# A change to a kernel

A Trainium2 kernel in Tile. Each change is traced through the code before it is run; then its result is given, and at the end why.

## The inputs

The reference program's inputs, by name, type and shape:

~~~text
x: float32 [4, 1024, 256]
ctx_1024: float32 [4, 77, 256]
_lenS2: int32 [4]
L0_attn_ln_w: float32 [256]
L0_attn_ln_b: float32 [256]
L0_attn_Wq: float32 [256, 256]
L0_attn_Wk: float32 [256, 256]
L0_attn_Wv: float32 [256, 512]
L0_attn_conv_q: float32 [256, 4]
L0_attn_conv_k: float32 [256, 4]
L0_attn_conv_v: float32 [512, 4]
L0_attn_Wb: float32 [256, 4]
L0_attn_Wa: float32 [256, 4]
L0_attn_A_log: float32 [4]
L0_attn_dt_bias: float32 [4]
L0_attn_Wg: float32 [256, 512]
L0_attn_norm_w: float32 [128]
L0_attn_Wo: float32 [512, 256]
L0_xattn_Wq: float32 [256, 1024]
L0_xattn_Wk: float32 [256, 1024]
L0_xattn_Wv: float32 [256, 1024]
L0_xattn_Wo: float32 [1024, 256]
L0_xattn_q_norm_w: float32 [64]
L0_xattn_k_norm_w: float32 [64]
L0_ffn_router_w: float32 [8, 256]
L0_ffn_gate_w: float32 [8, 256, 512]
L0_ffn_gate_b: float32 [8, 512]
L0_ffn_up_w: float32 [8, 256, 512]
L0_ffn_up_b: float32 [8, 512]
L0_ffn_down_w: float32 [8, 512, 256]
L0_ffn_down_b: float32 [8, 256]
~~~

## The kernel

This version passes the check below. Parts that the changes do not touch are left out, as marked.

~~~python
# ... lines 1 to 4 stand in the diff
from concourse import mybir
from concourse._compat import with_exitstack
F32 = mybir.dt.float32
I32 = mybir.dt.int32
AF = mybir.ActivationFunctionType
ALU = mybir.AluOpType
AX = mybir.AxisListType
PSUM = bass.MemoryType.PSUM
P = 128
B, T, D = 4, 1024, 256
NS = T // P
KC = D // P
H, HK, HV = 4, 64, 128
DV = H * HV
NCH = (2 * D + DV) // P
NQK = 2 * D // P
KCONV = 4
HALO = KCONV - 1
XH, XD, SC = 16, 64, 77
XC = XH * XD // P
# ... lines 25 to 31 stand in the diff
EW = 2 * KC * FF + FC * D
B_G, B_U, B_D = 0, NE * FF, 2 * NE * FF
C_LNW, C_LNB = 0, KC
C_CONV = 2 * KC
C_XQ = C_CONV + NCH * KCONV
C_XK = C_XQ + 1
C_GB = C_XK + 1
C_UB = C_GB + NE * FC
# ... lines 40 to 68 stand in the diff
    narrow[:, N_HEAD : N_HEAD + 2] = k // XD == np.arange(2)
# ... lines 70 to 76 stand in the diff
    nc = tc.nc
    mm = nc.tensor.matmul
    def bc(ap, shape):
        return ap.to_broadcast(shape)
    const = ctx.enter_context(tc.tile_pool(name="const", bufs=1))
    keep = ctx.enter_context(tc.tile_pool(name="keep", bufs=1))
    ps_pool = ctx.enter_context(tc.tile_pool(name="ps", bufs=8, space=PSUM))
    def bank(name):
        return ps_pool.tile([P, 512], F32, tag="bank", name=name)
    sq = const.tile([P, NSQ, P], F32, name="sq")
    nc.sync.dma_start(out=sq, in_=a["consts"])
    nw = const.tile([P, NNARROW], F32, name="nw")
    nc.sync.dma_start(out=nw, in_=a["narrow"])
    cols = const.tile([P, NCOLS], F32, name="cols")
    nc.sync.dma_start(out=cols, in_=a["cols"])
    rows = const.tile([P, NROWS], F32, name="rows")
    nc.sync.dma_start(out=rows, in_=a["rows"])
    ident, le, gt, nge, ones = (sq[:, n, :] for n in (K_ID, K_LE, K_GT, K_NGE, K_ONE))
    rw = const.tile([P, KC, NE], F32, name="rw")
# ... lines 96 to 101 stand in the diff
        nc.sync.dma_start(out=xt, in_=a["x"][:, i * P : (i + 1) * P, :].rearrange("b p d -> p b d"))
        xs.append(xt)
    xg = tc.dram_tile([NROW, D], F32, name="xg")
    yg = tc.dram_tile([NT * P, D], F32, name="yg")
    bd = tc.dram_tile([2 * NE * FC, P], F32, name="bd")
    pbr = bank("pbr")
    nc.tensor.transpose(pbr[0 : 2 * NE * FC, 0:P], cols[:, C_GB:NCOLS], ident)
    br = const.tile([2 * NE * FC, P], F32, name="br")
    nc.vector.tensor_copy(br, pbr[0 : 2 * NE * FC, 0:P])
# ... lines 111 to 119 stand in the diff
    def rsqrt(pool, src, n, eps, scale, name):
        r = pool.tile([P, n], F32, tag=name, name=name, bufs=4)
        nc.vector.tensor_scalar(r, src, scale, eps, ALU.mult, ALU.add)
        nc.gpsimd.tensor_tensor(r, r, nhalf[:, :n], ALU.pow)
        return r
    def layernorm(pool, dst, src, name):
        st = pool.tile([P, 6], F32, tag=f"st{name}", name=f"st{name}", bufs=4)
        mv = pool.tile([P, 2], F32, tag=f"mv{name}", name=f"mv{name}", bufs=4)
        nc.vector.bn_stats(st, src)
        nc.vector.bn_aggr(mv, st)
        r = rsqrt(pool, mv[:, 1:2], 1, EPS, 1.0, f"rs{name}")
        nc.vector.tensor_scalar(dst, src, mv[:, 0:1], r, ALU.subtract, ALU.mult)
    def interleave(*gens):
        gens = list(gens)
        while gens:
            for g in list(gens):
                if next(g, gens) is gens:
                    gens.remove(g)
# ... lines 138 to 144 stand in the diff
    off = 0
    for name, n in (("L0_attn_Wq", D), ("L0_attn_Wk", D), ("L0_attn_Wv", DV)):
        nc.scalar.dma_start(
            out=wqkv[:, :, off : off + n], in_=a[name].rearrange("(c p) n -> p c n", p=P)
        )
        off += n
    nc.scalar.dma_start(out=wba, in_=a["wba"].rearrange("(c p) n -> p c n", p=P))
    wg = wp.tile([P, KC, DV], F32, name="wg")
# ... lines 153 to 158 stand in the diff
    state = []
    for b in range(B):
# ... lines 161 to 170 stand in the diff
            layernorm(slab, n, xs[i][:, b, :], "a")
            nrm.append(n)
        for c in range(KC):
            pt = bank("pt")
            for b in range(B):
                nc.tensor.transpose(
                    pt[:, b * P : (b + 1) * P], nrm[b][:, c * P : (c + 1) * P], ident
# ... lines 178 to 185 stand in the diff
                ALU.add,
            )
        pb = bank("pb")
        pba = pb[:, 0 : B * 2 * H].rearrange("p (b n) -> p b n", b=B)
        for b in range(B):
# ... lines 191 to 197 stand in the diff
                )
        yield
        def small(name):
            return slab.tile([P, B, H], F32, tag=name, name=name)
        beta, za, u, s, s2, p, g = (small(n) for n in ("beta", "za", "u", "s", "s2", "p", "g"))
        nc.scalar.activation(beta, pba[:, :, 0:H], AF.Exp, scale=-1.0)
        nc.vector.tensor_tensor(
            za,
            pba[:, :, H : 2 * H],
            bc(rows[:, R_DT : R_DT + H].unsqueeze(1), [P, B, H]),
            ALU.add,
        )
        nc.vector.tensor_scalar_add(beta, beta, 1.0)
        nc.vector.reciprocal(beta, beta)
        nc.vector.scalar_tensor_tensor(u, za, -1.0, za, ALU.mult, ALU.max)
        nc.scalar.activation(u, u, AF.Exp, scale=-1.0)
        nc.vector.tensor_scalar_add(s, u, 2.0)
        nc.vector.reciprocal(s, s)
# ... lines 216 to 223 left out
        nc.vector.tensor_tensor(g, g, bc(nega.unsqueeze(1), [P, B, H]), ALU.mult)
        nc.vector.tensor_scalar_max(g, g, -1e30)
        pd = bank("pd")
        for n, m in enumerate((le, gt, ones)):
            mm(
                pd[:, n * B * H : (n + 1) * B * H],
                lhsT=m,
                rhs=g.rearrange("p b h -> p (b h)"),
                start=True,
                stop=True,
            )
# ... lines 235 to 442 stand in the diff
        for r in range(2):
            mm(
                py[:, r * 2 * HV : (r + 1) * 2 * HV],
                lhsT=wt[:, r, :],
                rhs=state[b][:, r, :],
                start=False,
# ... lines 449 to 461 stand in the diff
            )
        for h in range(H):
            mm(
                po[:, h * HV : (h + 1) * HV],
                lhsT=bp[:, h, 1, :],
                rhs=y[:, h, :],
                start=False,
                stop=h == H - 1,
            )
        pst = bank("pst")
        for h in range(H):
# ... lines 473 to 493 stand in the diff
        osq = work("sqr", [P, H, HV], bufs=3)
# ... lines 495 to 568 stand in the diff
    kbd = xk.tile([P, XC, B, 2 * SC], F32, name="kbd")
    nc.gpsimd.memset(kbd, 0.0)
    vs = xk.tile([SC, B, XH * XD], F32, name="vs")
    ctx_scope = ExitStack()
    cp = ctx_scope.enter_context(tc.tile_pool(name="cp", bufs=2))
    cx = cp.tile([SC, B, D], F32, name="cx", bufs=1)
    nc.sync.dma_start(out=cx, in_=a["ctx_1024"].rearrange("b s d -> s b d"))
    leni = cp.tile([P, B], I32, name="leni", bufs=1)
# ... lines 577 to 580 left out
    nc.vector.tensor_scalar(alive, lens[:SC], nw[:SC, N_PART : N_PART + 1], None, ALU.is_gt)
    bias = xk.tile([P, B, SC], F32, name="bias")
    for b in range(B):
        nc.vector.tensor_scalar(
            bias[:, b, :], nw[:, N_POS : N_POS + SC], lens[:, b : b + 1], -1e9, ALU.is_ge, ALU.mult
        )
    wqk = xk.tile([P, 1], F32, name="wqk")
    nc.vector.tensor_tensor(wqk, cols[:, C_XQ : C_XQ + 1], cols[:, C_XK : C_XK + 1], ALU.mult)
    cT = cp.tile([P, KC, B * SC], F32, name="cT", bufs=1)
    for c in range(KC):
        pt = bank("pc")
        for b in range(B):
            nc.tensor.transpose(
                pt[:, b * SC : (b + 1) * SC], cx[:, b, c * P : (c + 1) * P], ident[:SC, :SC]
            )
        nc.vector.tensor_copy(cT[:, c, :], pt[:, 0 : B * SC])
    def context(b):
        def projected(w, j):
            ps = bank("pkv")
            for kc in range(KC):
                mm(
                    ps[:SC, :],
                    lhsT=cT[:, kc, b * SC : (b + 1) * SC],
                    rhs=w[:, kc, j * 512 : (j + 1) * 512],
                    start=kc == 0,
                    stop=kc == KC - 1,
                )
            return ps[:SC, :]
        for j in range(2):
            pv = projected(xwv, j)
            yield
            nc.scalar.copy(vs[:, b, j * 512 : (j + 1) * 512], pv)
        for j in range(2):
            pk = projected(xwk, j)
            yield
            pk3 = pk.rearrange("p (h d) -> p h d", d=XD)
            ksq = cp.tile([SC, XH // 2, XD], F32, tag="ksq", name="ksq")
            nc.scalar.activation(ksq, pk3, AF.Square)
            ks = cp.tile([SC, XH // 2], F32, tag="ks", name="ks")
            nc.vector.tensor_reduce(ks, ksq, AX.X, ALU.add)
            kr = cp.tile([SC, XH // 2], F32, tag="kr", name="kr")
            nc.vector.tensor_scalar(kr, ks, 1.0 / XD, EPS, ALU.mult, ALU.add)
            nc.gpsimd.tensor_tensor(kr, kr, nhalf[:SC, : XH // 2], ALU.pow)
            nc.gpsimd.tensor_scalar_mul(kr, kr, alive[:, b : b + 1])
            kn = cp.tile([SC, XH // 2, XD], F32, tag="kn", name="kn", bufs=4)
            nc.vector.tensor_tensor(kn, pk3, bc(kr.unsqueeze(2), [SC, XH // 2, XD]), ALU.mult)
            yield
            pt = bank("pkt")
            for c in range(4):
                nc.tensor.transpose(
                    pt[:, c * SC : (c + 1) * SC],
                    kn[:, 2 * c : 2 * c + 2, :].rearrange("p h d -> p (h d)"),
                    ident[:SC, :SC],
                )
            yield
            for q in range(2):
                r = slice(q * XD, (q + 1) * XD)
                nc.vector.tensor_scalar_mul(
                    kbd[r, 4 * j : 4 * j + 4, b, q * SC : (q + 1) * SC],
                    pt[r, 0 : 4 * SC].rearrange("p (c s) -> p c s", s=SC),
                    wqk[r],
                )
    interleave(*(context(b) for b in range(B)))
    ctx_scope.close()
    xkv_scope.close()
    xq = x_scope.enter_context(tc.tile_pool(name="xq", bufs=2))
    def queries(i, t):
        xT = xp.tile([P, KC, B * P], F32, tag="xT", name="xT", bufs=1)
        for c in range(KC):
            pt = bank("pxt")
            for b in range(B):
                nc.tensor.transpose(
                    pt[:, b * P : (b + 1) * P], xs[i][:, b, c * P : (c + 1) * P], ident
                )
            yield
            nc.scalar.copy(xT[:, c, :], pt)
        t["qT"] = qT = xq.tile([P, XC, B * P], F32, tag="qT", name="qT")
        pss = bank("pss")
        for c in range(XC):
            pp = bank("pq")
            for kc in range(KC):
                mm(
                    pp,
                    lhsT=xwq[:, kc, c * P : (c + 1) * P],
                    rhs=xT[:, kc, :],
                    start=kc == 0,
                    stop=kc == KC - 1,
                )
            yield
            nc.scalar.copy(qT[:, c, :], pp)
            qsq = xp.tile([P, B * P], F32, tag="qsq", name="qsq")
            nc.scalar.activation(qsq, pp, AF.Square)
            yield
            for b in range(B):
                mm(
                    pss[:, b * XH + 2 * c : b * XH + 2 * c + 2],
                    lhsT=qsq[:, b * P : (b + 1) * P],
                    rhs=nw[:, N_HEAD : N_HEAD + 2],
# ... lines 679 to 681 left out
        ss = xp.tile([P, B, XH], F32, tag="qss", name="qss")
        nc.vector.tensor_copy(ss.rearrange("p b h -> p (b h)"), pss[:, 0 : B * XH])
        t["ss"] = ss
    def attend(i, b, t):
        rq = rsqrt(xp, t["ss"][:, b, :], XH, XD * EPS, 1.0, "rq")
        sc = xq.tile([P, XH, SC], F32, tag="sc", name="sc", bufs=4)
        for c0, n in ((0, 3), (3, 3), (6, 2)):
            ps = bank("psc")
            for c in range(c0, c0 + n):
                mm(
                    ps[:, (c - c0) * 2 * SC : (c - c0 + 1) * 2 * SC],
# ... lines 693 to 697 left out
            yield
            nc.vector.tensor_tensor(
                sc[:, 2 * c0 : 2 * (c0 + n), :],
                ps[:, 0 : n * 2 * SC].rearrange("p (h s) -> p h s", s=SC),
                bc(rq[:, 2 * c0 : 2 * (c0 + n)].unsqueeze(2), [P, 2 * n, SC]),
                ALU.mult,
            )
        nc.gpsimd.tensor_tensor(sc, sc, bc(bias[:, b : b + 1, :], [P, XH, SC]), ALU.add)
        yield
        top = xp.tile([P, XH], F32, tag="top", name="top", bufs=4)
        nc.vector.tensor_reduce(top, sc, AX.X, ALU.max)
        nc.vector.tensor_tensor(sc, sc, bc(top.unsqueeze(2), [P, XH, SC]), ALU.subtract)
        nc.scalar.activation(sc, sc, AF.Exp)
        yield
        den = xp.tile([P, XH], F32, tag="den", name="den", bufs=4)
        nc.vector.tensor_reduce(den, sc, AX.X, ALU.add)
        nc.vector.reciprocal(den, den)
        nc.gpsimd.tensor_tensor(sc, sc, bc(den.unsqueeze(2), [P, XH, SC]), ALU.mult)
        yield
        oT = xp.tile([P, XC, P], F32, tag="oT", name="oT", bufs=4)
        for g in range(4):
            pt = bank("pat")
            for h in range(4):
                nc.tensor.transpose(pt[:SC, h * P : (h + 1) * P], sc[:, 4 * g + h, :], ident)
            yield
            aT = xp.tile([SC, 4, P], F32, tag="aT", name="aT", bufs=3)
            if g % 2:
                nc.scalar.copy(aT.rearrange("p h t -> p (h t)"), pt[:SC, :])
            else:
                nc.vector.tensor_copy(aT.rearrange("p h t -> p (h t)"), pt[:SC, :])
            po = bank("pav")
            for h in range(4):
                r = slice((h % 2) * XD, (h % 2 + 1) * XD)
                mm(
                    po[r, (h // 2) * P : (h // 2 + 1) * P],
                    lhsT=vs[:, b, (4 * g + h) * XD : (4 * g + h + 1) * XD],
# ... lines 734 to 737 left out
            yield
            nc.scalar.copy(oT[:, 2 * g : 2 * g + 2, :].rearrange("p c t -> p (c t)"), po[:, 0 : 2 * P])
        px = bank("pxo")
        for c in range(XC):
            mm(px[:, 0:D], lhsT=oT[:, c, :], rhs=xwo[:, c, :], start=c == 0, stop=c == XC - 1)
        yield
        x2 = xp.tile([P, D], F32, tag="x2", name="x2")
        nc.vector.tensor_tensor(x2, xs[i][:, b, :], px[:, 0:D], ALU.add)
        layernorm(xp, xs[i][:, b, :], x2, "c")
    t = [{} for _ in range(NS)]
    interleave(queries(0, t[0]))
    for i in range(NS):
        ahead = [queries(i + 1, t[i + 1])] if i + 1 < NS else []
        interleave(*ahead, *(attend(i, b, t[i]) for b in range(B)))
    x_scope.close()
    xw_scope.close()
    ek = ctx.enter_context(tc.tile_pool(name="ek", bufs=1))
    r_scope = ExitStack()
    rp = r_scope.enter_context(tc.tile_pool(name="rp", bufs=1, side="right"))
    wall = ek.tile([P, NE * EW], F32, name="wall")
    for e in range(NE):
        for off, n, w in ((0, "gate_w", FF), (KC * FF, "up_w", FF), (2 * KC * FF, "down_w", D)):
# ... lines 760 to 764 left out
    ball = ek.tile([P, B_D + NE * D], F32, name="ball")
    nc.scalar.dma_start(out=ball[:, 0:B_D].rearrange("p (n c) -> p n c", c=P), in_=bc(bd.rearrange("(o n) c -> o n c", o=1), [P, 2 * NE * FC, P]))
    nc.scalar.dma_start(out=ball[:, B_D:], in_=bc(a["L0_ffn_down_b"].rearrange("(o e) d -> o (e d)", o=1), [P, NE * D]))
    def tiles():
        def t(name, shape, dt=F32):
            return rp.tile(shape, dt, name=name)
        full = t("full", [P, NE, T * B // P])
        nt, upto = t("nt", [P, NE]), t("upto", [P, NE])
        steps = nw[:, N_STEP : N_STEP + T * B // P].unsqueeze(1)
        count = t("count", [P, NE])
        nc.vector.tensor_tensor(count, free, nw[:, N_FREE : N_FREE + NE], ALU.subtract)
        nc.vector.tensor_tensor(
            full, bc(count.unsqueeze(2), [P, NE, T * B // P]), bc(steps, [P, NE, T * B // P]), ALU.is_gt
        )
        nc.vector.tensor_reduce(nt, full, AX.X, ALU.add)
        sq8 = t("sq8", [P, NE, NE])
        lt = nw[:, N_LT : N_LT + NE * NE].rearrange("p (e j) -> p e j", e=NE)
        nc.vector.tensor_tensor(sq8, bc(nt.unsqueeze(1), [P, NE, NE]), lt, ALU.mult)
        nc.vector.tensor_reduce(upto, sq8, AX.X, ALU.add)
        nc.vector.tensor_tensor(upto, upto, nt, ALU.add)
        past = t("past", [P, NT, NE])
        number = bc(nw[:, N_STEP : N_STEP + NT].unsqueeze(2), [P, NT, NE])
# ... lines 787 to 789 left out
        ex_, row = t("tex", [P, NT]), t("trow", [P, NT])
# ... lines 791 to 816 left out
    at = ek.tile([P, NS, B, 2], F32, name="at")
# ... lines 818 to 820 left out
    def route(i):
        xT = rp.tile([P, KC, B * P], F32, tag="xT", name="xT3")
        for c in range(KC):
            pt = bank("pet")
# ... lines 825 to 829 left out
        pr = bank("pr")
# ... lines 831 to 840 left out
        pw = rp.tile([P, B, NE], F32, tag="pw", name="pw")
# ... lines 842 to 850 left out
        big, same = (rp.tile([P, B, NE, NE], F32, tag=n, name=n) for n in ("big", "same"))
# ... lines 852 to 872 left out
        both = sel[:, 2].rearrange("p b e -> p (b e)")
# ... lines 874 to 915 left out
    ep = ctx.enter_context(tc.tile_pool(name="ep", bufs=2))
    SP, PE, DVE = (mybir.EngineType.SP, mybir.EngineType.PE, mybir.EngineType.DVE)
# ... lines 918 to 926 left out
    def turned(j):
        t = st[j]
        pt = bank("pmx")
# ... lines 930 to 933 left out
    def hidden(j):
# ... lines 935 to 939 left out
        pg, pu = bank("pgt"), bank("pup")
        for ps, off in ((pg, 0), (pu, KC * FF)):
# ... lines 942 to 949 left out
        sg = ep.tile([P, FF], F32, tag="sg", name="sge", bufs=2)
# ... lines 951 to 955 left out
    def turn_h(j):
        t = st[j]
        pt = bank("pmh")
# ... lines 959 to 978 left out
        for step, ahead in ((fetch, 3), (hidden, 0), (turn_h, -1), (turned, 1), (down, -1)):
# ... lines 980 to 1016 left out
def _laid_out(inputs):
# ... lines 1018 to 1021 left out
    cols = np.concatenate(
        [
# ... lines 1024 to 1026 left out
            np.tile(g["L0_xattn_q_norm_w"], P // XD).reshape(P, 1),
            np.tile(g["L0_xattn_k_norm_w"], P // XD).reshape(P, 1),
# ... lines 1029 to 1033 left out
    row = np.concatenate([g["L0_attn_A_log"], g["L0_attn_dt_bias"], g["L0_attn_norm_w"]])
    arrays = {k: g[k] for k in _WHOLE}
    arrays["cols"] = cols
    arrays["rows"] = np.tile(row[None, :], (P, 1))
# ... lines 1038 to 1056 left out
~~~

## The check

Each version is built for the chip and then run in the instruction-level simulator with its race detector on. The run must end, and the outputs must be finite and agree with the reference within bounds. A version can fail by a data race, a semaphore race, a deadlock, NaN or inf, wrong values, a read of memory that it has not written, or a refusal by the build. The simulator fills memory that was never written with NaN and refuses most reads of bytes that still belong to an earlier tile. Tile gives a tile its slot at its first write; tiles of one tag take their slots in the order in which the code first writes them, while other ready work may be reordered; a deadlock over slots is found when the kernel is built.

## Change 1, to the kernel above

~~~diff
--- before.py
+++ after.py
@@ -1,4 +1,5 @@
 from contextlib import ExitStack
+from itertools import chain
 import numpy as np
 import concourse.bass as bass
 import concourse.tile as tile
@@ -25,7 +26,8 @@
 NE, FF = 8, 512
 FC = FF // P
 EPS = 1e-5
-LEVELS = (2, 4, 8, 16, 32, 64)
+Q = 32
+NQ = P // Q
 NT = (2 * B * T + NE * (P - 1)) // P
 STRIDE = B * T
 NROW = NE * STRIDE + NE * P
@@ -40,29 +42,23 @@
 NCOLS = C_UB + NE * FC
 R_ALOG, R_DT, R_NW = 0, H, 2 * H
 NROWS = 2 * H + HV
-K_ID, K_LE, K_GT, K_NGE, K_ONE, K_M1, K_M1T = range(7)
-K_LEV = 7
-NSQ = K_LEV + len(LEVELS)
+K_ID, K_LE, K_GT, K_NGE, K_ONE = range(5)
+NSQ = 5
 N_POS, N_PART, N_HEAD = 0, SC, SC + 1
 N_LT = N_HEAD + 2
 N_FREE = N_LT + NE * NE
 N_STEP = N_FREE + NE
-NNARROW = N_STEP + max(NT, B * T // P)
+N_UNIT = N_STEP + max(NT, B * T // P)
+NNARROW = N_UNIT + Q * Q // 2
 def _consts():
     k = np.arange(P)[:, None]
     c = np.arange(P)[None, :]
-    def level(m):
-        return (k // m == c // m + 1) & ((c // m) % 2 == 0)
     sq = np.zeros((NSQ, P, P), np.float32)
     sq[K_ID] = k == c
     sq[K_LE] = k <= c
     sq[K_GT] = k > c
     sq[K_NGE] = -1.0 * (c >= k)
     sq[K_ONE] = 1.0
-    sq[K_M1] = level(1)
-    sq[K_M1T] = level(1).T
-    for n, m in enumerate(LEVELS):
-        sq[K_LEV + n] = level(m)
     narrow = np.zeros((P, NNARROW), np.float32)
     narrow[:, N_POS : N_POS + SC] = np.arange(SC)
     narrow[:, N_PART] = np.arange(P)
@@ -70,7 +66,10 @@
     e = np.arange(NE)
     narrow[:, N_LT : N_LT + NE * NE] = (e[None, :] < e[:, None]).reshape(-1)
     narrow[:, N_FREE : N_FREE + NE] = e * STRIDE - 1
-    narrow[:, N_STEP:] = np.arange(NNARROW - N_STEP) * P
+    narrow[:, N_STEP:N_UNIT] = np.arange(N_UNIT - N_STEP) * P
+    unit = np.eye(Q, dtype=np.float32).reshape(Q // 2, 2, Q)
+    narrow[: P // 2, N_UNIT:] = unit[:, 0].reshape(-1)
+    narrow[P // 2 :, N_UNIT:] = unit[:, 1].reshape(-1)
     return np.ascontiguousarray(sq.transpose(1, 0, 2)), narrow
 @with_exitstack
 def kernel_body(ctx: ExitStack, tc: tile.TileContext, a: dict, out: bass.AP):
@@ -96,6 +95,8 @@
     nc.scalar.dma_start(out=rw, in_=a["rwT"].rearrange("(c p) e -> p c e", p=P))
     nhalf = const.tile([P, XH], F32, name="nhalf")
     nc.gpsimd.memset(nhalf, -0.5)
+    phalf = const.tile([P, B], F32, name="phalf")
+    nc.gpsimd.memset(phalf, 0.5)
     xs = []
     for i in range(NS):
         xt = keep.tile([P, B, D], F32, tag=f"xs{i}", name=f"xs{i}")
@@ -111,9 +112,16 @@
     nc.sync.dma_start(out=bd, in_=br)
     zero = const.tile([P, 1, D], F32, name="zero")
     nc.gpsimd.memset(zero, 0.0)
+    ab = tc.dram_tile([2 * NQ * B * H, Q * Q], F32, name="ab")
+    ub = tc.dram_tile([2 * B * P, H * P], F32, name="ub")
+    for j in range(2):
+        nc.scalar.dma_start(
+            out=ub[j * B * P : (j + 1) * B * P, :].rearrange("(p r) (c d) -> p (r c) d", p=P, d=D),
+            in_=bc(zero, [P, B * H * P // D, D]),
+        )
     def clear(i):
         n = NROW // NS
-        nc.sync.dma_start(
+        nc.scalar.dma_start(
             out=xg[i * n : (i + 1) * n, :].rearrange("(p r) d -> p r d", p=P),
             in_=bc(zero, [P, n // P, D]),
         )
@@ -138,7 +146,7 @@
     scan_scope, proj_scope = ExitStack(), ExitStack()
     wp = scan_scope.enter_context(tc.tile_pool(name="dw", bufs=1))
     wk = scan_scope.enter_context(tc.tile_pool(name="dwk", bufs=2))
-    slab = scan_scope.enter_context(tc.tile_pool(name="dslab", bufs=3))
+    slab = scan_scope.enter_context(tc.tile_pool(name="dslab", bufs=2))
     pj = proj_scope.enter_context(tc.tile_pool(name="pj", bufs=1, side="right"))
     wqkv = pj.tile([P, KC, NCH * P], F32, name="wqkv")
     wba = pj.tile([P, KC, 2 * H], F32, name="wba")
@@ -153,6 +161,13 @@
     nc.scalar.dma_start(out=wg, in_=a["L0_attn_Wg"].rearrange("(c p) n -> p c n", p=P))
     wo = wp.tile([P, H, D], F32, name="wo")
     nc.scalar.dma_start(out=wo, in_=a["L0_attn_Wo"].rearrange("(h p) n -> p h n", p=P))
+    pnw = bank("pnw")
+    nc.tensor.transpose(pnw[:, 0:P], rows[:, R_NW : R_NW + HV], ident)
+    nwc = wp.tile([P, 1], F32, name="nwc")
+    nc.vector.tensor_scalar_mul(nwc, pnw[:, 0:1], HV**0.5)
+    nc.vector.tensor_scalar_mul(
+        wo.rearrange("p h n -> p (h n)"), wo.rearrange("p h n -> p (h n)"), nwc
+    )
     nega = pj.tile([P, H], F32, name="nega")
     nc.scalar.activation(nega, rows[:, R_ALOG : R_ALOG + H], AF.Exp)
     nc.vector.tensor_scalar(nega, nega, 1e30, -1.0, ALU.min, ALU.mult)
@@ -161,10 +176,35 @@
         s = wp.tile([P, 2, 2 * HV], F32, tag=f"state{b}", name=f"state{b}")
         nc.gpsimd.memset(s, 0.0)
         state.append(s)
-    halo = pj.tile([P, NCH, B, HALO], F32, name="halo")
-    nc.gpsimd.memset(halo, 0.0)
+    before = []
+    def convolve(dst, c, nT):
+        w0 = C_CONV + c * KCONV
+        for j in range(2):
+            pp = bank("pp")
+            for kc in range(KC):
+                mm(
+                    pp[:, 0 : 2 * (HALO + P)],
+                    lhsT=wqkv[:, kc, c * P : (c + 1) * P],
+                    rhs=nT[:, kc, 2 * j : 2 * j + 2, :].rearrange("p b t -> p (b t)"),
+                    start=kc == 0,
+                    stop=kc == KC - 1,
+                )
+            yield
+            pre = pp[:, 0 : 2 * (HALO + P)].rearrange("p (b t) -> p b t", b=2)
+            ch = dst[:, 2 * j : 2 * j + 2, :]
+            nc.scalar.activation(ch, pre[:, :, 0:P], AF.Identity, scale=cols[:, w0 : w0 + 1])
+            for n in range(1, KCONV):
+                nc.vector.scalar_tensor_tensor(
+                    ch, pre[:, :, n : n + P], cols[:, w0 + n : w0 + n + 1], ch, ALU.mult, ALU.add
+                )
+        nc.scalar.activation(dst, dst, AF.Silu)
     def project(i, made):
-        nT = slab.tile([P, KC, B * P], F32, tag="nT", name="nT")
+        nT = slab.tile([P, KC, B, HALO + P], F32, tag="nT", name="nT")
+        if i:
+            nc.gpsimd.tensor_copy(nT[:, :, :, 0:HALO], before[-1][:, :, :, P:])
+        else:
+            nc.gpsimd.memset(nT[:, :, :, 0:HALO], 0.0)
+        before.append(nT)
         nrm = []
         for b in range(B):
             n = pj.tile([P, D], F32, tag="nrm", name="nrm", bufs=4)
@@ -178,8 +218,8 @@
                 )
             yield
             nc.vector.tensor_scalar(
-                nT[:, c, :],
-                pt,
+                nT[:, c, :, HALO:],
+                pt.rearrange("p (b t) -> p b t", b=B),
                 cols[:, C_LNW + c : C_LNW + c + 1],
                 cols[:, C_LNB + c : C_LNB + c + 1],
                 ALU.mult,
@@ -191,7 +231,7 @@
             for kc in range(KC):
                 mm(
                     pba[:, b, :],
-                    lhsT=nT[:, kc, b * P : (b + 1) * P],
+                    lhsT=nT[:, kc, b, HALO:],
                     rhs=wba[:, kc, :],
                     start=kc == 0,
                     stop=kc == KC - 1,
@@ -235,208 +275,241 @@
         yield
         ex = slab.tile([P, 3, B, H], F32, tag="ex", name="ex")
         nc.scalar.activation(ex.rearrange("p n b h -> p (n b h)"), pd[:, 0 : 3 * B * H], AF.Exp)
-        nb, cw, cd = (small(n) for n in ("nb", "cw", "cd"))
-        nc.vector.tensor_scalar_mul(nb, beta, -1.0)
-        nc.vector.tensor_scalar_mul(cw, ex[:, 0], -1.0)
-        nc.vector.tensor_tensor(cd, ex[:, 1], beta, ALU.mult)
         el = slab.tile([P, B, 2], F32, tag="el", name="el")
         whole = ex[:, 2].rearrange("p b (r q) -> p b r q", q=2)
         for par in range(2):
             h0 = par * HK
             nc.vector.tensor_copy(el[h0 : h0 + HK], whole[h0 : h0 + HK, :, :, par])
-        chans = []
-        for c in range(NCH):
-            pp = bank("pp")
-            for kc in range(KC):
-                mm(
-                    pp,
-                    lhsT=wqkv[:, kc, c * P : (c + 1) * P],
-                    rhs=nT[:, kc, :],
-                    start=kc == 0,
-                    stop=kc == KC - 1,
-                )
-            yield
-            pre = pj.tile([P, B, HALO + P], F32, tag="pre", name="pre", bufs=2)
-            nc.gpsimd.tensor_copy(pre[:, :, 0:HALO], halo[:, c])
-            nc.scalar.copy(pre[:, :, HALO:], pp.rearrange("p (b t) -> p b t", b=B))
-            nc.gpsimd.tensor_copy(halo[:, c], pre[:, :, P : P + HALO])
-            ch = pj.tile([P, B, P], F32, tag=f"ch{c}", name="ch", bufs=2)
-            w0 = C_CONV + c * KCONV
-            nc.vector.tensor_scalar_mul(ch, pre[:, :, 0:P], cols[:, w0 : w0 + 1])
-            for j in range(1, KCONV):
-                nc.vector.scalar_tensor_tensor(
-                    ch, pre[:, :, j : j + P], cols[:, w0 + j : w0 + j + 1], ch, ALU.mult, ALU.add
-                )
-            nc.scalar.activation(ch, ch, AF.Silu)
-            chans.append(ch)
-        made.update(nT=nT, chans=chans, g=g, ex=ex, nb=nb, cw=cw, cd=cd, el=el)
+        qw = slab.tile([P, B, 2, H], F32, tag="qw", name="qw")
+        nc.vector.tensor_copy(qw[:, :, 0, :], ex[:, 0])
+        nc.vector.tensor_scalar_mul(qw[:, :, 1, :], ex[:, 0], -1.0)
+        kq = [slab.tile([P, 2, B, P], F32, tag=f"kq{r}", name="kq") for r in range(2)]
+        pss = bank("pss")
+        for r in range(2):
+            for n in range(2):
+                yield from convolve(kq[r][:, n], (1 - n) * 2 + r, nT)
+                sqr = wk.tile([P, B, P], F32, tag="sqr", name="sqr", bufs=3)
+                nc.scalar.activation(sqr, kq[r][:, n], AF.Square)
+                yield
+                for b in range(B):
+                    o = (n * B + b) * H + 2 * r
+                    mm(
+                        pss[:, o : o + 2],
+                        lhsT=sqr[:, b, :],
+                        rhs=nw[:, N_HEAD : N_HEAD + 2],
+                        start=True,
+                        stop=True,
+                    )
+        yield
+        eq, rk, ik, nb, cd = (small(n) for n in ("eq", "rk", "ik", "nb", "cd"))
+        both = pss[:, 0 : 2 * B * H].rearrange("p (n b h) -> p n b h", n=2, b=B)
+        nc.vector.tensor_scalar(eq, both[:, 1], 1e-6, EPS * HV * HK, ALU.add, ALU.mult)
+        nc.vector.tensor_scalar_add(ik, both[:, 0], 1e-6)
+        nc.vector.reciprocal(rk, ik)
+        nc.gpsimd.tensor_tensor(ik, ik, bc(phalf.unsqueeze(2), [P, B, H]), ALU.pow)
+        nc.vector.scalar_tensor_tensor(nb, beta, -1.0, rk, ALU.mult, ALU.mult)
+        nc.vector.scalar_tensor_tensor(cd, ex[:, 1], -1.0, nb, ALU.mult, ALU.mult)
+        made.update(nT=nT, kq=kq, g=g, nb=nb, cd=cd, ik=ik, eq=eq, el=el, qw=qw)
+    def values(made):
+        made["v"] = v = [slab.tile([P, B, P], F32, tag=f"v{c}", name="v") for c in range(H)]
+        for c in range(H):
+            yield from convolve(v[c], NQK + c, made["nT"])
     def work(name, shape, **kw):
         return wk.tile(shape, F32, tag=name, name=name, **kw)
-    def scale(dst, src, by, n):
-        nc.gpsimd.tensor_tensor(dst, src, bc(by.unsqueeze(2), [P, H, n]), ALU.mult)
-    def prepare(b, made, t):
-        g, ex, chans = made["g"], made["ex"], made["chans"]
-        pt = bank("ptok")
-        for c in range(NQK):
-            nc.tensor.transpose(pt[:, c * P : (c + 1) * P], chans[c][:, b, :], ident)
+    def prepare(i, b, made, t):
+        g, kq = made["g"], made["kq"]
         ee = work("ee", [P, H, 2, P])
         nc.gpsimd.tensor_tensor(
             ee[:, :, 1, :], bc(le.unsqueeze(1), [P, H, P]), bc(g[:, b, :].unsqueeze(2), [P, H, P]), ALU.mult
         )
         yield
-        pt3 = pt.rearrange("p (h d) -> p h d", d=HK)
-        sqr = work("sqr", [P, 2 * H, HK], bufs=3)
-        nc.scalar.activation(sqr, pt3, AF.Square)
-        ss = slab.tile([P, 2 * H], F32, tag="ss", name="ss", bufs=4)
-        nc.vector.tensor_reduce(ss, sqr, AX.X, ALU.add)
-        rr = rsqrt(slab, ss, 2 * H, 1e-6, 1.0, "rr")
-        nc.gpsimd.tensor_scalar_mul(rr[:, 0:H], rr[:, 0:H], HK**-0.5)
         pe = bank("pe")
         mm(pe, lhsT=gt, rhs=ee[:, :, 1, :], start=True, stop=True)
         nc.scalar.activation(ee[:, :, 0, :], pe.rearrange("p (h t) -> p h t", h=H), AF.Exp)
-        scale(ee[:, :, 0, :], ee[:, :, 0, :], made["nb"][:, b, :], P)
         nc.gpsimd.tensor_tensor(
             ee[:, :, 1, :], ee[:, :, 0, :], bc(nge.unsqueeze(1), [P, H, P]), ALU.mult
         )
         yield
-        qk = work("qk", [P, 2 * H, HK])
-        nc.vector.tensor_tensor(qk, pt3, bc(rr.unsqueeze(2), [P, 2 * H, HK]), ALU.mult)
-        t["kw"], t["kd"] = work("kw", [P, H, HK], bufs=4), work("kd", [P, H, HK], bufs=4)
-        qd = work("qd", [P, H, HK], bufs=3)
-        scale(qd, qk[:, :H], ex[:, 0, b, :], HK)
-        scale(t["kw"], qk[:, H:], made["cw"][:, b, :], HK)
-        scale(t["kd"], qk[:, H:], made["cd"][:, b, :], HK)
+        t["bp"] = bp = work("bp", [P, H, 2, P], bufs=6)
+        for par in range(2):
+            h0 = slice(par * HK, (par + 1) * HK)
+            pk = bank("pk")
+            for r in range(2):
+                mm(
+                    pk[:, r * 2 * P : (r + 1) * 2 * P],
+                    lhsT=kq[r][h0, 0, b, :],
+                    rhs=kq[r][h0, :, b, :],
+                    start=True,
+                    stop=True,
+                )
+            yield
+            for r in range(2):
+                h = 2 * r + par
+                nc.vector.scalar_tensor_tensor(
+                    bp[:, h],
+                    pk[:, r * 2 * P : (r + 1) * 2 * P].rearrange("p (n t) -> p n t", n=2),
+                    made["nb"][:, b, h : h + 1],
+                    ee[:, h],
+                    ALU.mult,
+                    ALU.mult,
+                )
+        for j in range(NQ):
+            r0 = ((i % 2) * NQ + j) * B * H + b * H
+            nc.sync.dma_start(
+                out=ab[r0 : r0 + H, :].rearrange("h (s t) -> s h t", s=Q),
+                in_=bp[j * Q : (j + 1) * Q, :, 0, j * Q : (j + 1) * Q],
+            )
+    def blocks(i, parts):
+        n = NQ * B * H
+        am = slab.tile([P, Q, Q], F32, tag="am", name="am", bufs=1)
+        for half in range(2):
+            nc.sync.dma_start(
+                out=am[half * n : (half + 1) * n].rearrange("p s t -> p (s t)"),
+                in_=ab[(i % 2) * n : (i % 2 + 1) * n, :],
+            )
+        ut = slab.tile([P, Q // 2, Q], F32, tag="ut", name="ut", bufs=1)
+        pr = slab.tile([P, Q // 2, Q], F32, tag="pr", name="pr", bufs=1)
+        nc.gpsimd.tensor_copy(ut.rearrange("p r t -> p (r t)"), nw[:, N_UNIT:])
+        yield
+        for k in range(Q - 1):
+            r, w = k // 2 + 1, Q - 1 - k
+            nc.vector.tensor_tensor(
+                pr[:, :r, :w],
+                bc(ut[:, :r, k : k + 1], [P, r, w]),
+                bc(am[:, k : k + 1, k + 1 :], [P, r, w]),
+                ALU.mult,
+            )
+            nc.vector.tensor_tensor(
+                ut[:, :r, k + 1 :], ut[:, :r, k + 1 :], pr[:, :r, :w], ALU.add
+            )
+            if k % 4 == 3:
+                yield
+        base = (i % 2) * B * P
+        whole = ub[base : base + B * P, :].rearrange(
+            "(b j r q) (h c) -> q j b h r c", b=B, j=NQ, q=2, h=H
+        )
+        for j in range(NQ):
+            for half in range(2):
+                p0 = half * n + j * B * H
+                for b in range(B):
+                    nc.sync.dma_start(
+                        out=whole[half, j, b, :, :, j * Q : (j + 1) * Q],
+                        in_=ut[p0 + b * H : p0 + (b + 1) * H],
+                    )
+        for b in range(B):
+            parts[b]["tt"] = tt = work("tt", [P, H, P], bufs=5)
+            nc.sync.dma_start(
+                out=tt.rearrange("p h t -> p (h t)"), in_=ub[base + b * P : base + (b + 1) * P, :]
+            )
+    def invert(t):
+        bp, tt = t["bp"], t["tt"]
+        pw = bank("pw")
+        for h in range(H):
+            nc.tensor.transpose(pw[:, h * P : (h + 1) * P], tt[:, h, :], ident)
+        yield
+        tr = work("tr", [P, H, P])
+        nc.scalar.copy(tr.rearrange("p h t -> p (h t)"), pw)
+        lo, hi = slice(0, Q), slice(Q, 2 * Q)
+        early, late = (slice(0, Q), slice(2 * Q, 3 * Q)), (slice(Q, 2 * Q), slice(3 * Q, P))
+        pl = bank("pl")
+        for h in range(H):
+            for e, l in zip(early, late):
+                mm(
+                    pl[l, h * Q : (h + 1) * Q],
+                    lhsT=bp[e, h, 0, l],
+                    rhs=tr[e, h, e],
+                    start=True,
+                    stop=True,
+                )
+        yield
+        p1 = work("p1", [P, H, P], bufs=3)
+        for n, l in enumerate(late):
+            (nc.scalar.copy if n else nc.vector.tensor_copy)(
+                p1[l, :, 0:Q], pl[l, 0 : H * Q].rearrange("p (h t) -> p h t", h=H)
+            )
+        pu = bank("pu")
+        for h in range(H):
+            for e, l in zip(early, late):
+                mm(
+                    pu[e, h * Q : (h + 1) * Q],
+                    lhsT=p1[l, h, 0:Q],
+                    rhs=tt[l, h, l],
+                    start=True,
+                    stop=True,
+                )
+            mm(pu[hi, h * Q : (h + 1) * Q], lhsT=tt[hi, h, hi], rhs=p1[hi, h, 0:Q], start=True, stop=True)
+        yield
+        pu3 = pu[:, 0 : H * Q].rearrange("p (h t) -> p h t", h=H)
+        nc.vector.tensor_copy(tr[hi, :, lo], pu3[hi])
+        for n, (e, l) in enumerate(zip(early, late)):
+            (nc.vector.tensor_copy if n else nc.scalar.copy)(tt[e, :, l], pu3[e])
+        e, l = slice(0, P // 2), slice(P // 2, P)
+        pl = bank("pl")
+        for h in range(H):
+            mm(pl[l, h * HK : (h + 1) * HK], lhsT=bp[e, h, 0, l], rhs=tr[e, h, e], start=True, stop=True)
+        yield
+        nc.vector.tensor_copy(p1[l, :, 0:HK], pl[l, 0 : H * HK].rearrange("p (h t) -> p h t", h=H))
+        pu = bank("pu")
+        for h in range(H):
+            mm(pu[e, h * HK : (h + 1) * HK], lhsT=p1[l, h, 0:HK], rhs=tt[l, h, l], start=True, stop=True)
+        yield
+        nc.vector.tensor_copy(tt[e, :, l], pu[e, 0 : H * HK].rearrange("p (h t) -> p h t", h=H))
+    def scan(i, b, made, t):
+        tt, bp, nT, kq = t["tt"], t["bp"], made["nT"], made["kq"]
+        pt = bank("ptok")
+        for n in range(2):
+            for r in range(2):
+                c = 2 * n + r
+                nc.tensor.transpose(pt[:, c * P : (c + 1) * P], kq[r][:, 1 - n, b, :], ident)
         pv = bank("pv")
         for c in range(H):
-            nc.tensor.transpose(pv[:, c * P : (c + 1) * P], chans[NQK + c][:, b, :], ident)
-        yield
-        t["vt"] = work("vt", [P, H, HV], bufs=4)
-        nc.scalar.copy(t["vt"].rearrange("p h v -> p (h v)"), pv)
-        pq = bank("pq")
-        for r in range(2):
-            for n, h0 in enumerate((H, 0)):
-                nc.tensor.transpose(
-                    pq[:, (2 * r + n) * P : (2 * r + n + 1) * P],
-                    qk[:, h0 + 2 * r : h0 + 2 * r + 2, :].rearrange("p h d -> p (h d)"),
-                    ident,
-                )
-        yield
-        kqT = work("kqT", [P, 2, 2, P])
-        nc.scalar.copy(kqT.rearrange("p r n t -> p (r n t)"), pq)
+            nc.tensor.transpose(pv[:, c * P : (c + 1) * P], made["v"][c][:, b, :], ident)
+        yield
+        qk = work("qk", [P, 2 * H, HK])
+        nc.vector.tensor_tensor(
+            qk,
+            pt.rearrange("p (h d) -> p h d", d=HK),
+            bc(made["qw"][:, b].rearrange("p n h -> p (n h)").unsqueeze(2), [P, 2 * H, HK]),
+            ALU.mult,
+        )
+        kd, vt = work("kd", [P, H, HK]), work("vt", [P, H, HV])
+        for h in range(H):
+            nc.scalar.activation(
+                kd[:, h], pt[:, (H + h) * HK : (H + h + 1) * HK], AF.Identity,
+                scale=made["cd"][:, b, h : h + 1],
+            )
+            nc.scalar.activation(
+                vt[:, h], pv[:, h * HV : (h + 1) * HV], AF.Identity,
+                scale=made["ik"][:, b, h : h + 1],
+            )
         pqd = bank("pqd")
         for r in range(2):
             nc.tensor.transpose(
                 pqd[:, r * P : (r + 1) * P],
-                qd[:, 2 * r : 2 * r + 2, :].rearrange("p h d -> p (h d)"),
+                qk[:, 2 * r : 2 * r + 2, :].rearrange("p h d -> p (h d)"),
                 ident,
             )
-        yield
-        t["qdT"] = work("qdT", [P, 2, P], bufs=4)
-        nc.scalar.copy(t["qdT"].rearrange("p r t -> p (r t)"), pqd[:, 0 : 2 * P])
-        t["bp"] = bp = work("bp", [P, H, 2, P], bufs=4)
-        for par in range(2):
-            h0 = par * HK
-            pk = bank("pk")
-            for r in range(2):
-                mm(
-                    pk[:, r * 2 * P : (r + 1) * 2 * P],
-                    lhsT=kqT[h0 : h0 + HK, r, 0, :],
-                    rhs=kqT[h0 : h0 + HK, r, :, :].rearrange("p n t -> p (n t)"),
-                    start=True,
-                    stop=True,
-                )
-            yield
-            nc.vector.tensor_tensor(
-                bp.rearrange("p (r q) n t -> p r q (n t)", q=2)[:, :, par, :],
-                pk.rearrange("p (r x) -> p r x", r=2),
-                ee.rearrange("p (r q) n t -> p r q (n t)", q=2)[:, :, par, :],
-                ALU.mult,
-            )
-    def invert(t):
-        bp = t["bp"]
-        pw = bank("pw")
-        for h in range(H):
-            nc.tensor.transpose(pw[:, h * P : (h + 1) * P], bp[:, h, 0, :], ident)
-        tr = work("tr", [P, H, P], bufs=4)
-        t["tt"] = tt = work("tt", [P, H, P], bufs=4)
-        ib = bc(ident.unsqueeze(1), [P, H, P])
-        m1, m1t = (bc(sq[:, n, :].unsqueeze(1), [P, H, P]) for n in (K_M1, K_M1T))
-        nc.gpsimd.tensor_tensor(tt, bp[:, :, 0, :], m1t, ALU.mult)
-        nc.gpsimd.tensor_tensor(tt, tt, ib, ALU.add)
-        yield
-        nc.vector.tensor_tensor(tr, pw.rearrange("p (h t) -> p h t", h=H), m1, ALU.mult)
-        nc.vector.tensor_tensor(tr, tr, ib, ALU.add)
-        for n, m in enumerate(LEVELS):
-            def half(x, k, m=m):
-                return x.rearrange("p h (j k m) -> p h j k m", k=2, m=m)[:, :, :, k, :]
-            pl = bank("pl")
-            for h in range(H):
-                mm(
-                    pl[:, h * HK : (h + 1) * HK],
-                    lhsT=bp[:, h, 0, :],
-                    rhs=half(tr, 0)[:, h],
-                    start=True,
-                    stop=True,
-                )
-            p1 = work("p1", [P, H, P], bufs=4)
-            nc.gpsimd.memset(half(p1, 1), 0.0)
-            yield
-            mask = half(sq[:, K_LEV + n : K_LEV + n + 1, :], 0)
-            nc.vector.tensor_tensor(
-                half(p1, 0),
-                pl[:, 0 : H * HK].rearrange("p (h j m) -> p h j m", h=H, m=m),
-                bc(mask, [P, H, HK // m, m]),
-                ALU.mult,
-            )
-            pu = bank("pu")
-            for h in range(H):
-                if m < P // 2:
-                    mm(
-                        pu[:, h * HK : (h + 1) * HK],
-                        lhsT=tt[:, h, :],
-                        rhs=half(p1, 0)[:, h],
-                        start=True,
-                        stop=True,
-                    )
-                mm(
-                    pu[:, (H + h) * HK : (H + h + 1) * HK],
-                    lhsT=p1[:, h, :],
-                    rhs=half(tt, 1)[:, h],
-                    start=True,
-                    stop=True,
-                )
-            yield
-            for k, x in ((0, tr), (1, tt)):
-                if k == 1 or m < P // 2:
-                    nc.vector.tensor_tensor(
-                        half(x, k),
-                        half(x, k),
-                        pu[:, k * H * HK : (k + 1) * H * HK].rearrange(
-                            "p (h j m) -> p h j m", h=H, m=m
-                        ),
-                        ALU.add,
-                    )
-    def scan(i, b, made, t):
-        tt, bp, nT = t["tt"], t["bp"], made["nT"]
         pwt = bank("pwt")
         for h in range(H):
             h0 = (h % 2) * HK
             mm(
                 pwt[h0 : h0 + HK, (h // 2) * P : (h // 2 + 1) * P],
-                lhsT=t["kw"][:, h, :],
+                lhsT=qk[:, H + h, :],
                 rhs=tt[:, h, :],
                 start=True,
                 stop=True,
             )
         yield
-        wt = work("qd", [P, 2, P], bufs=3)
+        qdT = work("qdT", [P, 2, P])
+        nc.scalar.copy(qdT.rearrange("p r t -> p (r t)"), pqd[:, 0 : 2 * P])
+        wt = work("wt", [P, 2, P])
         nc.scalar.copy(wt.rearrange("p r t -> p (r t)"), pwt[:, 0 : 2 * P])
         py = bank("py")
         for h in range(H):
             mm(
                 py[:, h * HV : (h + 1) * HV],
                 lhsT=tt[:, h, :],
-                rhs=t["vt"][:, h, :],
+                rhs=vt[:, h, :],
                 start=h == 0,
                 stop=False,
             )
@@ -449,13 +522,13 @@
                 stop=r == 1,
             )
         yield
-        y = work("p1", [P, H, HV], bufs=4)
+        y = work("y", [P, H, HV])
         nc.vector.tensor_copy(y.rearrange("p h v -> p (h v)"), py)
         po = bank("po")
         for r in range(2):
             mm(
                 po[:, r * 2 * HV : (r + 1) * 2 * HV],
-                lhsT=t["qdT"][:, r, :],
+                lhsT=qdT[:, r, :],
                 rhs=state[b][:, r, :],
                 start=r == 0,
                 stop=False,
@@ -473,21 +546,17 @@
             h0 = (h % 2) * HK
             mm(
                 pst[h0 : h0 + HK, (h // 2) * HV : (h // 2 + 1) * HV],
-                lhsT=t["kd"][:, h, :],
+                lhsT=kd[:, h, :],
                 rhs=y[:, h, :],
                 start=True,
                 stop=True,
             )
         for h in range(H):
             r, q = h // 2, h % 2
-            s = state[b][q * HK : (q + 1) * HK, r, q * HV : (q + 1) * HV]
+            rows_ = slice(q * HK, (q + 1) * HK)
+            s = state[b][rows_, r, q * HV : (q + 1) * HV]
             nc.vector.scalar_tensor_tensor(
-                s,
-                s,
-                made["el"][q * HK : (q + 1) * HK, b, r : r + 1],
-                pst[q * HK : (q + 1) * HK, r * HV : (r + 1) * HV],
-                ALU.mult,
-                ALU.add,
+                s, s, made["el"][rows_, b, r : r + 1], pst[rows_, r * HV : (r + 1) * HV], ALU.mult, ALU.add
             )
         yield
         po3 = po.rearrange("p (h v) -> p h v", h=H)
@@ -495,74 +564,76 @@
         nc.scalar.activation(osq, po3, AF.Square)
         so = slab.tile([P, H], F32, tag="so", name="so", bufs=4)
         nc.vector.tensor_reduce(so, osq, AX.X, ALU.add)
-        ro = rsqrt(slab, so, H, EPS, 1.0 / HV, "ro")
+        nc.vector.tensor_tensor(so, so, made["eq"][:, b, :], ALU.add)
+        nc.gpsimd.tensor_tensor(so, so, nhalf[:, :H], ALU.pow)
         yield
         pg = bank("pg")
         for kc in range(KC):
             mm(
                 pg,
-                lhsT=nT[:, kc, b * P : (b + 1) * P],
+                lhsT=nT[:, kc, b, HALO:],
                 rhs=wg[:, kc, :],
                 start=kc == 0,
                 stop=kc == KC - 1,
             )
         sg = work("sqr", [P, H, HV], bufs=3)
         nc.scalar.activation(sg, pg.rearrange("p (h v) -> p h v", h=H), AF.Silu)
-        nc.gpsimd.tensor_tensor(
-            sg, sg, bc(rows[:, R_NW : R_NW + HV].unsqueeze(1), [P, H, HV]), ALU.mult
-        )
-        og = work("tr", [P, H, HV], bufs=4)
-        nc.vector.tensor_tensor(og, po3, bc(ro.unsqueeze(2), [P, H, HV]), ALU.mult)
+        og = work("og", [P, H, HV])
+        nc.vector.tensor_tensor(og, po3, bc(so.unsqueeze(2), [P, H, HV]), ALU.mult)
         nc.gpsimd.tensor_tensor(og, og, sg, ALU.mult)
         yield
         pot = bank("pot")
         for h in range(H):
             nc.tensor.transpose(pot[:, h * P : (h + 1) * P], og[:, h, :], ident)
         yield
-        ot = work("tt", [P, H, P], bufs=4)
+        ot = work("ot", [P, H, P])
         nc.scalar.copy(ot.rearrange("p h t -> p (h t)"), pot)
         px = bank("px")
         for h in range(H):
             mm(px[:, 0:D], lhsT=ot[:, h, :], rhs=wo[:, h, :], start=h == 0, stop=h == H - 1)
         yield
-        x1 = work("qd", [P, D], bufs=3)
+        x1 = work("kd", [P, D])
         nc.vector.scalar_tensor_tensor(x1, xs[i][:, b, :], 2.0, px[:, 0:D], ALU.mult, ALU.add)
         layernorm(slab, xs[i][:, b, :], x1, "b")
     made = [{} for _ in range(NS)]
     parts = [[{} for _ in range(B)] for _ in range(NS)]
-    def ready(i, b):
-        while "chans" not in made[i]:
-            yield
-        yield from prepare(b, made[i], parts[i][b])
-    def turn(i, b):
-        if i >= 0:
-            yield from scan(i, b, made[i], parts[i][b])
-        if i + 1 < NS:
-            yield from ready(i + 1, b)
+    def scans(i, *batches):
+        return [scan(i, b, made[i], parts[i][b]) for b in batches]
+    def prepared(i):
+        gens = [prepare(i, b, made[i], parts[i][b]) for b in range(B)]
+        return [chain(*gens[n::2]) for n in range(2)]
+    def inverted(i):
+        gens = [invert(parts[i][b]) for b in range(B)]
+        return [chain(*gens[n::2]) for n in range(2)]
     interleave(project(0, made[0]))
-    interleave(*(ready(0, b) for b in (0, 1)))
+    interleave(*prepared(0))
+    interleave(blocks(0, parts[0]), values(made[0]))
     for i in range(NS):
         clear(i)
-        ahead = [project(i + 1, made[i + 1])] if i + 1 < NS else []
-        interleave(*(invert(parts[i][b]) for b in (0, 1)), *(turn(i - 1, b) for b in (2, 3)), *ahead)
         if i + 1 == NS:
             break
-        interleave(*(invert(parts[i][b]) for b in (2, 3)), *(turn(i, b) for b in (0, 1)))
+        n = i + 1
+        interleave(*inverted(i), project(n, made[n]))
+        interleave(*prepared(n), *scans(i, 0, 1))
+        interleave(blocks(n, parts[n]), *scans(i, 2, 3), values(made[n]))
     proj_scope.close()
     xw_scope, xkv_scope = ExitStack(), ExitStack()
-    xw = xw_scope.enter_context(tc.tile_pool(name="xw", bufs=1, side="right"))
     xkv = xkv_scope.enter_context(tc.tile_pool(name="xkv", bufs=1, side="right"))
+    xwk = xkv.tile([P, KC, XH * XD], F32, name="xwk")
+    xwv = xkv.tile([P, KC, XH * XD], F32, name="xwv")
+    def xload(w, n):
+        nc.sync.dma_start(out=w, in_=a[f"L0_xattn_{n}"].rearrange("(c p) n -> p c n", p=P))
+    xload(xwk, "Wk")
+    xload(xwv, "Wv")
+    interleave(*inverted(i))
+    interleave(*scans(i, 0, 1))
+    interleave(*scans(i, 2, 3))
+    scan_scope.close()
+    xw = xw_scope.enter_context(tc.tile_pool(name="xw", bufs=1))
     xwq = xw.tile([P, KC, XH * XD], F32, name="xwq")
     xwo = xw.tile([P, XC, D], F32, name="xwo")
-    xwk = xkv.tile([P, KC, XH * XD], F32, name="xwk")
-    xwv = xkv.tile([P, KC, XH * XD], F32, name="xwv")
-    for w, n in ((xwk, "Wk"), (xwv, "Wv"), (xwq, "Wq"), (xwo, "Wo")):
-        nc.sync.dma_start(
-            out=w, in_=a[f"L0_xattn_{n}"].rearrange("(c p) n -> p c n", p=P)
-        )
-    interleave(*(invert(parts[i][b]) for b in (2, 3)), *(turn(i, b) for b in (0, 1)))
-    interleave(*(turn(i, b) for b in (2, 3)))
-    scan_scope.close()
+    xload(xwq, "Wq")
+    xload(xwo, "Wo")
     x_scope = ExitStack()
     xk = x_scope.enter_context(tc.tile_pool(name="xk", bufs=1))
     xp = x_scope.enter_context(tc.tile_pool(name="xp", bufs=2))
~~~

### Trace

**Step 1. The hunks in order.**
- Imports and constants: `chain` is imported. `LEVELS` and the mask squares go, so `NSQ = 5`. `Q = 32`, `NQ = 4`. `nw` gains 512 columns at `N_UNIT`.
- Setup: `phalf`, DRAM tiles `ab` [128, 1024] and `ub` [1024, 512], zero fills of `ub`. `clear` moves to the scalar queue.
- Pools: `slab` goes from 3 to 2 bufs. `wo` is scaled by `nwc` through bank `pnw`.
- `project`: `halo` is replaced by three extra columns in `nT`. `convolve` is new; `kq0/kq1`, `qw`, `eq`, `rk`, `ik` and bank `pss` appear. `values` makes `v0..v3`.
- `prepare`: `bp` has 6 bufs, and its diagonal blocks go to `ab`.
- `blocks`: `am`, `ut`, `pr` (1 buf each), `ub`, and `tt` (5 bufs).
- `invert`: 32-wide and then 64-wide merges.
- `scan`: new tags `wt`, `y`, `og`, `ot`; normalisation is folded into `so`.
- Driver: new interleaving; `xw` moves left after `scan_scope.close()`.

**Step 2. Is every new constant well shaped?** N_STEP is 77+1+2+64+8 = 152. NT is 9208//128 = 71, so N_UNIT = 223 and NNARROW = 735. `unit[:, 0]` is [16, 32], 512 values, which fits `nw[:, N_UNIT:]`. Partitions 0-63 hold even identity rows and 64-127 odd ones. `N_STEP:N_UNIT` keeps its 71 values.

**Step 3. Halo.** For i = 0 a memset covers columns 0:3. Otherwise `before[-1][:, :, :, P:]` is columns 128..130, tokens 125..127, read before `before.append(nT)`. Projection has no bias, so a zero halo gives zero as before. Each `pp` matmul has N = 2*131 = 262, below 512. Taps n = 0..3 multiply `pre[n : n+P]`, as in the old code.

**Step 4. Scaling algebra.** `kq[r][:, 0]` comes from channel 2+r (k) and `[:, 1]` from r (q); `pss` uses n = 0 for k, and `eq` reads `both[:, 1]`, which is q. With `nb = -beta/|k|^2`, A'[s,t] = A[s,t]|kt|/|ks|, so the inverse carries the same factor. `vt` is scaled by `ik` = |k| and the k part of `qk` by -exp on raw k, so y' = |kt| y. In `po`, raw k times `nb` times y' leaves beta k̂ y. `cd = -ex1*nb` does the same for the state. The output carries |q|sqrt(HK), matched by `EPS * HV * HK` in `eq` and `HV**0.5` in `nwc`. `pnw` column 0 is the norm weight by value channel, the partition of `wo`. The removed scales are all accounted for.

**Step 5. Is the missing mask in `ee[:, :, 0]` harmful?** Below the diagonal it is exp(0) = 1, so `bp[..., 0, :]` is unmasked there. `blocks` reads only `am[:, k, k+1:]`, and `invert` reads `bp[e, h, 0, l]` with l after e. Both are strictly upper. The n = 1 half is masked by `nge`. This closes.

**Step 6. `blocks` by hand.** n = 64; partition half*64 + j*16 + b*4 + h matches `r0`. k = 0: r = 1, w = 31, rows 0 and 1; row 1 has ut[1,0] = 0. k = 15: r = 8, w = 16. k = 30: r = 16, w = 1. Column t receives the sum over s < t of U[:,s]A[s,t], the unit upper inverse. Store: in `(b j r q)` the row is 32j + 2r + q, with q = half. Shapes are [4,16,32] on both sides. Off-diagonal blocks of `ub` come from the zero fills, 8 runs of 256 per partition, both halves. Tile orders those overlapping DRAM tile accesses.

**Step 7. `invert`.** p1 = M21·T1 with `lhsT=bp[e,h,0,l]`, `rhs=tr[e,h,e]`. `tt[e,l]` = p1ᵀ·tt[l,l] and `tr[hi,lo]` = tt[hi,hi]ᵀ·p1. The second merge needs only tr[0:64, 0:64], all present. p1 reads stay in the partitions and columns written: 32:64 and 96:128 by 0:32, then 64:128 by 0:64.

**Step 8. Do different row tiles collide in a bank?** In `pl`, row tile 0 writes quadrant 1 and row tile 64 writes quadrant 3. In `pu`, rows 32:64 write quadrants 0 and 1, and rows 96:128 write quadrant 2. The Trainium skill's PSUM page measures the collision for row tiles in one bank × quadrant, and none here share a quadrant. It also quotes a stricter vendor sentence about row tiles sharing a bank, so some doubt remains. Starts 0/32/64/96 are legal tile positions. Every matmul is a closed `start=True, stop=True` group, so cleared bits do no harm. ScalarE and VectorE reads of `pl` are serialised by bank.

**Step 9. Slots.** `bp`: at call 4 of the prepare chains, batches 0 and 1 take slots 5 and 6. Batches 2 and 3 are first written at call 8, while scans 0 and 1 read `bp` for the last time at call 4. `tt`: blocks writes at call 9, and scans 2 and 3 last read theirs at call 3. `nT`, `kq`, `v`, `qw`, `el` have two generations live, with the older one finished in code order. Banks: a scan holds at most about three, prepare one, `project` two with `pss`; eight suffice. `kd` is last read at `pst`, before `x1` takes its tag.

**Step 10. Space, in bytes.** const 8160, keep 32768, dw 16416, wk 86016. slab: 8384 + 16384 + 16384 + 8192 + 1536 + 704 + 896 = 52480. The left side is 195840. With pj 12384 the total is 208224. With xkv 16384 in the tail it is 212224, against about 208 KiB. The same sum for the old version is about 212128, so growth at the peak is 96 bytes. It fits by about 600; left-out lines could hold small tiles.

**Step 11. Remaining operands.** GpSimd gets only SBUF operands (`phalf`, `nhalf`, `nT`). `scalar_tensor_tensor` on `pk` has one PSUM tensor. `made["v"]` and `t["tt"]` are read lazily, after `values` and `blocks` have run. `xw` opens after the left scan pools close, and closes after `x_scope`, in stack order. Final `i` is 7 after the break, and `clear(7)` has been called.

**Step 12. Weighing.** No certain fault follows. The riskiest new access is the row-tiled write `pl[l, h * Q : (h + 1) * Q]`, closed by `early, late = ...`, which gives each row tile its own quadrants. The thin space margin comes second. The forecast is a pass.

Verdict before the run: it passes the check (chance of passing: 79 in 100).

### Result

The version passed the check. It also gave the right result on a Trainium2 chip.

## Why change 1 passed

A near version failed with a data race:

~~~text
PsumBankConflict: PSUM bank conflict (core 0): PE WRITE(py_1075) and the earlier PE WRITE(py_1075) both use PSUM bank 3, partitions 0-31, and nothing orders them: the earlier instruction is PE instruction #304 and engine PE is only synchronized with PE instructions through #298. PSUM collision: two Tensor Engine matmuls from different row tiles (stationary operands at SBUF partitions 0 and 64, tiling mode 64x128) write the same PSUM bank quadrant (partitions 0-127 and 0-127) without ordering. The PE array runs different row tiles of one tiling mode concurrently; on trn2 this is NRT error 1004 (PSUM_COLLISION) at 4 or more fp32 columns per matmul and silently wrong sums at 1-2 columns.
[cut]
~~~

From that version to this one (the hunks that bear on the fault; one other is left out):

~~~diff
--- before.py
+++ after.py
@@ -174,5 +174,5 @@
     state = []
     for b in range(B):
-        s = wp.tile([P, 2, HV], F32, tag=f"state{b}", name=f"state{b}")
+        s = wp.tile([P, 2, 2 * HV], F32, tag=f"state{b}", name=f"state{b}")
         nc.gpsimd.memset(s, 0.0)
         state.append(s)
@@ -455,13 +455,4 @@
         yield
         nc.vector.tensor_copy(tt[e, :, l], pu[e, 0 : H * HK].rearrange("p (h t) -> p h t", h=H))
-    def with_state(ps, w, h, b, start, stop):
-        h0 = slice((h % 2) * HK, (h % 2 + 1) * HK)
-        mm(
-            ps[:, h * HV : (h + 1) * HV],
-            lhsT=w[h0, h // 2, :],
-            rhs=state[b][h0, h // 2, :],
-            start=start,
-            stop=stop,
-        )
     def scan(i, b, made, t):
         tt, bp, nT, kq = t["tt"], t["bp"], made["nT"], made["kq"]
@@ -515,20 +506,40 @@
         nc.scalar.copy(wt.rearrange("p r t -> p (r t)"), pwt[:, 0 : 2 * P])
         py = bank("py")
-        for h in (0, 2):
-            with_state(py, wt, h, b, h == 0, False)
-        for h in range(H):
-            mm(py[:, h * HV : (h + 1) * HV], lhsT=tt[:, h, :], rhs=vt[:, h, :], start=False, stop=False)
-        for h in (1, 3):
-            with_state(py, wt, h, b, False, h == 3)
+        for h in range(H):
+            mm(
+                py[:, h * HV : (h + 1) * HV],
+                lhsT=tt[:, h, :],
+                rhs=vt[:, h, :],
+                start=h == 0,
+                stop=False,
+            )
+        for r in range(2):
+            mm(
+                py[:, r * 2 * HV : (r + 1) * 2 * HV],
+                lhsT=wt[:, r, :],
+                rhs=state[b][:, r, :],
+                start=False,
+                stop=r == 1,
+            )
         yield
         y = work("y", [P, H, HV])
         nc.vector.tensor_copy(y.rearrange("p h v -> p (h v)"), py)
         po = bank("po")
-        for h in (0, 2):
-            with_state(po, qdT, h, b, h == 0, False)
-        for h in range(H):
-            mm(po[:, h * HV : (h + 1) * HV], lhsT=bp[:, h, 1, :], rhs=y[:, h, :], start=False, stop=False)
-        for h in (1, 3):
-            with_state(po, qdT, h, b, False, h == 3)
+        for r in range(2):
+            mm(
+                po[:, r * 2 * HV : (r + 1) * 2 * HV],
+                lhsT=qdT[:, r, :],
+                rhs=state[b][:, r, :],
+                start=r == 0,
+                stop=False,
+            )
+        for h in range(H):
+            mm(
+                po[:, h * HV : (h + 1) * HV],
+                lhsT=bp[:, h, 1, :],
+                rhs=y[:, h, :],
+                start=False,
+                stop=h == H - 1,
+            )
         pst = bank("pst")
         for h in range(H):
@@ -541,8 +552,10 @@
                 stop=True,
             )
-        for r in range(2):
-            s = state[b][:, r, :]
+        for h in range(H):
+            r, q = h // 2, h % 2
+            rows_ = slice(q * HK, (q + 1) * HK)
+            s = state[b][rows_, r, q * HV : (q + 1) * HV]
             nc.vector.scalar_tensor_tensor(
-                s, s, made["el"][:, b, r : r + 1], pst[:, r * HV : (r + 1) * HV], ALU.mult, ALU.add
+                s, s, made["el"][rows_, b, r : r + 1], pst[rows_, r * HV : (r + 1) * HV], ALU.mult, ALU.add
             )
         yield
~~~

The easiest break is two row tiles meeting in one PSUM bank and quadrant. The Trainium skill's PSUM page says such TensorE writes collide.

In the scan, the state product uses the whole contraction: `lhsT=wt[:, r, :]` with `rhs=state[b][:, r, :]`. The state is `[P, 2, 2 * HV]`, zeroed once. Its update writes only `state[b][rows_, r, q * HV : (q + 1) * HV]`, so the zero off-diagonal halves keep two heads apart inside one 128-row matmul.

The near version packed the state to `[P, 2, HV]` and used `w[h0, h // 2, :]`, a 64-row operand starting at partition 0 or 64. The message names `py`, both row tiles and partitions 0-127. Full-height matmuls stood between the two pairs in code, yet the checker still found nothing ordering them. The full-height state matmuls and the wide state also stand in the passing kernel and protected it there.

The new 32-row matmuls stay apart. In `pl`, rows 0:32 write partitions 32:64 and rows 64:96 write 96:128. In `pu`, rows 32:64 write partitions 0:64 and rows 96:128 write 64:96. In `prepare`, each `par` has its own `pk` bank.

The trace in hindsight. The forecast was right. Step 8 decided it for `pl` and `pu`, but never tested the `pk` pair or the state matmuls into `py` and `po`, where the near version failed.

Step 10 is false in "The same sum for the old version is about 212128" and "growth at the peak is 96 bytes". With 32-byte padding the printed old tiles give 162528 on the left and 49760 in `pj`, 212288 in all, so the peak falls by 64. Its new total, 212224, recounts correctly, though it assumes no unseen tiles.

The result settles the space doubt. The simulator and chip passes also show this quadrant split working, despite the stricter vendor sentence.

To carry over. When a matmul is cut to part of the contraction rows, list each operand's start partition and each output's bank and quadrants; two row tiles of one tiling mode must not write the same bank and quadrant with nothing ordering them, and full-height matmuls issued between them did not count as ordering here.
